# A change to a kernel

A Trainium2 kernel in Tile for eight cores. Each change is traced through the code before it is run; then its result is given, and at the end why.

## The inputs

From the reference program:

~~~python
kernel_name = 'mk_prb_d1_jaxref_r4_b81d77'
~~~

The reference program's inputs, by name, type and shape, before any split over the cores:

~~~text
L0_attn_tokens: bfloat16 [16, 512, 256]
L0_attn_Wqg: bfloat16 [256, 1280]
L0_attn_Wkv: bfloat16 [256, 1280]
L0_attn_Wout: bfloat16 [1024, 256]
L0_ffn_router_weight: bfloat16 [16, 256]
L0_ffn_e_bias: bfloat16 [16]
L0_ffn_gate_w: bfloat16 [16, 128, 256]
L0_ffn_up_w: bfloat16 [16, 128, 256]
L0_ffn_down_w: bfloat16 [16, 256, 128]
L0_ffn_sh_gate_w: bfloat16 [256, 256]
L0_ffn_sh_up_w: bfloat16 [256, 256]
L0_ffn_sh_down_w: bfloat16 [256, 256]
~~~

## The kernel

This version passes the check below.

~~~python
import numpy as np
import concourse.bass as bass
import concourse.tile as tile
from concourse import mybir
from concourse.kernels.custom_comms.mesh import tile_mesh_allgather_device
BF = mybir.dt.bfloat16
F32 = mybir.dt.float32
ALU = mybir.AluOpType
AF = mybir.ActivationFunctionType
AX = mybir.AxisListType
def input_shard_spec():
    return {"L0_attn_tokens": (("core_a", "core_b", "hbm"), None, None)}
def _consts():
    c = np.zeros((128, 128 + 32 + 2 + 2 + 16 + 128), np.float32)
    c[:, :128] = np.eye(128)
    for p in range(128):
        hh = p // 16
        par, s = hh % 2, hh // 2
        for m in range(2):
            c[p, 128 + 16 * m + 8 * par + 4 * m + s] = 1.0
        c[p, 160 + p // 64] = 1.0
        c[p, 162 + par] = 1.0
    for g in range(4):
        for h in range(4):
            c[:, 164 + 4 * g + h] = 1.0 if h < g else 0.0
    c[:, 180:308] = 1.0
    c[:, 180:308:16] = 0.0
    return c
def kernel(tc, ins, outs):
    nc = tc.nc
    x = ins["L0_attn_tokens"]
    Wqg = ins["L0_attn_Wqg"]
    Wkv = ins["L0_attn_Wkv"]
    Wout = ins["L0_attn_Wout"]
    out = outs[0]
    V, S, P, T = nc.vector, nc.scalar, nc.gpsimd, nc.tensor
    NB, TB, NT = 2, 4, 8
    NE = 18
    ctab = nc.inline_tensor(_consts())
    fT_dram = nc.dram_tensor("fT_dram", [NB, 2, 8, 512], BF)
    cT_dram = nc.dram_tensor("cT_dram", [16, 1024], BF)
    import contextlib
    with contextlib.ExitStack() as ctx:
        def pool(name, bufs, **k):
            return ctx.enter_context(tc.tile_pool(name=name, bufs=bufs, **k))
        cp = pool("const", 1)
        wp = pool("w", 1)
        pp = pool("work", 2)
        ps_sim = pool("pssim", 2, space=bass.MemoryType.PSUM)
        ps_gu = pool("psgu", 2, space=bass.MemoryType.PSUM)
        ps_ag = pool("psag", 1, space=bass.MemoryType.PSUM)
        ps_ac = pool("psac", 1, space=bass.MemoryType.PSUM)
        x_sb = cp.tile([128, NT, 256], BF, name="x_sb")
        xv = x.rearrange("b (t p) c -> p (b t) c", p=128)
        cst = cp.tile([128, 308], F32, name="cst")
        wqg = pp.tile([128, 2, 16, 80], BF, name="wqg", tag="vs")
        wkv = wp.tile([128, 2, 16, 80], BF, name="wkv")
        bias_bc = cp.tile([128, 16], BF, name="bias_bc")
        nc.sync.dma_start(out=x_sb[:, 0:2, :], in_=xv[:, 0:2, :])
        nc.scalar.dma_start(out=x_sb[:, 2:4, :], in_=xv[:, 2:4, :])
        nc.sync.dma_start(out=cst[:], in_=ctab[:, :])
        nc.gpsimd.dma_start(out=wkv[:], in_=Wkv.rearrange("(k p) (h d) -> p k h d", p=128, d=80))
        nc.gpsimd.dma_start(out=wqg[:], in_=Wqg.rearrange("(k p) (h d) -> p k h d", p=128, d=80))
        nc.sync.dma_start(out=x_sb[:, 4:8, :], in_=xv[:, 4:8, :])
        nc.sync.dma_start(out=bias_bc[:], in_=ins["L0_ffn_e_bias"][:].partition_broadcast(128))
        rwT = cp.tile([128, 2, 16], BF, name="rwT")
        nc.sync.dma_start_transpose(rwT[:], ins["L0_ffn_router_weight"][:, :])
        xraw = pp.tile([128, 2, 1024], BF, name="xraw", tag="fbc")
        nc.sync.dma_start_transpose(xraw[:], x.rearrange("b n c -> (b n) c"))
        gT = wp.tile([128, 2, NE * 128], BF, name="gT")
        uT = wp.tile([128, 2, NE * 128], BF, name="uT")
        dT = wp.tile([128, NE, 256], BF, name="dT")
        gw = ins["L0_ffn_gate_w"].rearrange("e i h -> (e i) h")
        uw = ins["L0_ffn_up_w"].rearrange("e i h -> (e i) h")
        dw = ins["L0_ffn_down_w"].rearrange("e h i -> (e h) i")
        nc.sync.dma_start_transpose(gT[:, :, 2048:2304], ins["L0_ffn_sh_gate_w"][:, :])
        nc.sync.dma_start_transpose(uT[:, :, 2048:2304], ins["L0_ffn_sh_up_w"][:, :])
        nc.sync.dma_start_transpose(gT[:, :, 0:2048], gw)
        nc.sync.dma_start_transpose(uT[:, :, 0:2048], uw)
        nc.sync.dma_start_transpose(dT[:, 0:16, :].rearrange("p e h -> p (e h)"), dw)
        nc.sync.dma_start_transpose(dT[:, 16:18, :], ins["L0_ffn_sh_down_w"][:, :])
        wo = wp.tile([128, 8, 256], BF, name="wo")
        wov = Wout.rearrange("(i c par d) n -> c par d i n", c=2, par=2, d=64)
        for c in range(2):
            for par in range(2):
                nc.sync.dma_start(out=wo[64 * c:64 * c + 64, 4 * par:4 * par + 4, :], in_=wov[c, par])
        warm = cp.tile([128, 1], F32, name="warm")
        V.memset(warm[:], 0.0)
        S.activation(warm[:], warm[:], AF.Silu)
        ident = cp.tile([128, 128], BF, name="ident")
        V.tensor_copy(ident[:], cst[:, 0:128])
        sel = cp.tile([128, 34], BF, name="sel")
        V.tensor_copy(sel[:], cst[:, 128:162])
        ones = cp.tile([128, 128], BF, name="ones")
        V.memset(ones[:], 1.0)
        mask = [cst[:, 162:163], cst[:, 163:164]]
        tri = cst[:, 164:180]
        scan0 = cst[:, 180:308]
        wq = cp.tile([128, 2, 256], BF, name="wq")
        wk = cp.tile([128, 2, 256], BF, name="wk")
        wg = wp.tile([128, 2, 2, 512], BF, name="wg")
        for k in range(2):
            P.tensor_copy(wq[:, k, :].rearrange("p (h d) -> p h d", d=16), wqg[:, k, :, 0:16])
            P.tensor_copy(wk[:, k, :].rearrange("p (h d) -> p h d", d=16), wkv[:, k, :, 0:16])
            for par in range(2):
                P.tensor_copy(wg[:, k, par, :].rearrange("p (h d) -> p h d", d=64), wqg[:, k, par::2, 16:80])
        I32 = mybir.dt.int32
        def rsqrt(y, xin, n):
            t = pp.tile([128, n], F32, name="nt%d" % n)
            V.tensor_scalar(t[:].bitcast(I32), xin.bitcast(I32), 1, None, ALU.arith_shift_right)
            V.tensor_scalar(y.bitcast(I32), t[:].bitcast(I32), -1.0, 1597463007.0, ALU.mult, ALU.add)
            for _ in range(2):
                V.tensor_tensor(t[:], y, y, ALU.mult)
                V.scalar_tensor_tensor(t[:], t[:], -0.5, xin, ALU.mult, ALU.mult)
                V.scalar_tensor_tensor(y, t[:], 1.5, y, ALU.add, ALU.mult)
        mv = cp.tile([128, NT, 2], F32, name="mv")
        rstd = cp.tile([128, NT], F32, name="rstd")
        vare = cp.tile([128, NT], F32, name="vare")
        xnT = cp.tile([128, 2, 1024], BF, name="xnT")
        for b in range(NB):
            ts4 = slice(4 * b, 4 * b + 4)
            for t in range(4 * b, 4 * b + 4):
                st = pp.tile([128, 6], F32, name="st")
                V.bn_stats(st[:], x_sb[:, t, :])
                V.bn_aggr(mv[:, t, :], st[:])
            V.tensor_scalar(vare[:, ts4], mv[:, ts4, 1], 1e-5, None, ALU.add)
            rsqrt(rstd[:, ts4], vare[:, ts4], 4)
            for t in range(4 * b, 4 * b + 4):
                xn = pp.tile([128, 256], BF, name="xn")
                V.tensor_scalar(xn[:], x_sb[:, t, :], mv[:, t, 0:1], rstd[:, t:t + 1], ALU.subtract, ALU.mult)
                pt = ps_gu.tile([128, 2, 128], BF, name="pt", tag="gu")
                for k in range(2):
                    T.transpose(pt[:, k, :], xn[:, k * 128:(k + 1) * 128], ident[:])
                S.copy(xnT[:, :, t * 128:(t + 1) * 128], pt[:])
        def router():
            lg = ps_gu.tile([128, NT + 1, 16], F32, name="lg", tag="gu")
            for t in range(NT):
                for k in range(2):
                    T.matmul(lg[:, t, :], xraw[:, k, t * 128:(t + 1) * 128], rwT[:, k, :], start=(k == 0), stop=(k == 1))
            for k in range(2):
                T.matmul(lg[:, NT, :], ones[:], rwT[:, k, :], start=(k == 0), stop=(k == 1))
            n = [0]
            def r3(a, b_=16):
                n[0] += 1
                return cp.tile([128, NT, a, b_] if b_ != 16 else [128, NT, a], F32, name="rt%d" % n[0])
            lgs = cp.tile([128, NT + 1, 16], F32, name="lgs")
            V.tensor_copy(lgs[:], lg[:])
            a0 = r3(16)
            V.tensor_tensor(a0[:], mv[:, :, 0:1].broadcast_to([128, NT, 16]), lgs[:, NT:NT + 1, :].broadcast_to([128, NT, 16]), ALU.mult)
            V.tensor_tensor(a0[:], lgs[:, 0:NT, :], a0[:], ALU.subtract)
            V.tensor_tensor(a0[:], a0[:], rstd[:].unsqueeze(2).broadcast_to([128, NT, 16]), ALU.mult)
            th = r3(16)
            S.activation(th[:], a0[:], AF.Tanh, scale=0.5)
            sc = r3(16)
            V.tensor_scalar(sc[:], th[:], 0.5, 0.5, ALU.mult, ALU.add)
            sb_ = r3(16)
            V.tensor_tensor(sb_[:], sc[:], bias_bc[:].unsqueeze(1).broadcast_to([128, NT, 16]), ALU.add)
            s4 = sb_[:].rearrange("p t (g e) -> p t g e", e=4)
            mx, mn = r3(4, 2), r3(4, 2)
            V.tensor_tensor(mx[:], s4[:, :, :, 0:2], s4[:, :, :, 2:4], ALU.max)
            V.tensor_tensor(mn[:], s4[:, :, :, 0:2], s4[:, :, :, 2:4], ALU.min)
            t1, t2, t3 = r3(4, 1), r3(4, 1), r3(4, 1)
            V.tensor_tensor(t1[:], mx[:, :, :, 0:1], mx[:, :, :, 1:2], ALU.max)
            V.tensor_tensor(t2[:], mx[:, :, :, 0:1], mx[:, :, :, 1:2], ALU.min)
            V.tensor_tensor(t3[:], mn[:, :, :, 0:1], mn[:, :, :, 1:2], ALU.max)
            V.tensor_tensor(t2[:], t2[:], t3[:], ALU.max)
            V.tensor_tensor(t1[:], t1[:], t2[:], ALU.add)
            gs = t1[:].rearrange("p t g o -> p t (g o)")
            ga = gs.unsqueeze(2).broadcast_to([128, NT, 4, 4])
            gb = gs.unsqueeze(3).broadcast_to([128, NT, 4, 4])
            gt, ge = r3(4, 4), r3(4, 4)
            V.tensor_tensor(gt[:], ga, gb, ALU.is_gt)
            V.tensor_tensor(ge[:], ga, gb, ALU.is_equal)
            V.tensor_tensor(ge[:].rearrange("p t g h -> p t (g h)"), ge[:].rearrange("p t g h -> p t (g h)"), tri.unsqueeze(1).broadcast_to([128, NT, 16]), ALU.mult)
            V.tensor_tensor(gt[:], gt[:], ge[:], ALU.add)
            rk = r3(4, 1)
            V.tensor_reduce(rk[:].rearrange("p t g o -> p (t g o)"), gt[:].rearrange("p t g h -> p (t g) h"), AX.X, ALU.add)
            V.tensor_scalar(rk[:], rk[:], 1.5, None, ALU.is_lt)
            ms = r3(16)
            V.tensor_tensor(ms[:].rearrange("p t (g e) -> p t g e", e=4), s4, rk[:].broadcast_to([128, NT, 4, 4]), ALU.mult)
            m8 = r3(8)
            for t in range(NT):
                V.max(m8[:, t, :], ms[:, t, :])
            thr = m8[:, :, 3:4].broadcast_to([128, NT, 16])
            sg, se = r3(16), r3(16)
            V.tensor_tensor(sg[:], ms[:], thr, ALU.is_gt)
            V.tensor_tensor(se[:], ms[:], thr, ALU.is_equal)
            need = cp.tile([128, NT], F32, name="need")
            V.tensor_reduce(need[:], sg[:], AX.X, ALU.add)
            V.tensor_scalar(need[:], need[:], -1.0, 4.5, ALU.mult, ALU.add)
            pe = r3(16)
            V.tensor_tensor_scan(pe[:].rearrange("p t e -> p (t e)"), scan0, se[:].rearrange("p t e -> p (t e)"), 0.0, ALU.mult, ALU.add)
            V.tensor_tensor(pe[:], pe[:], need[:].unsqueeze(2).broadcast_to([128, NT, 16]), ALU.is_lt)
            V.tensor_tensor(se[:], se[:], pe[:], ALU.mult)
            V.tensor_tensor(sg[:], sg[:], se[:], ALU.add)
            V.tensor_tensor(sc[:], sc[:], sg[:], ALU.mult)
            sm = cp.tile([128, NT], F32, name="sm")
            V.tensor_reduce(sm[:], sc[:], AX.X, ALU.add)
            V.tensor_scalar(sm[:], sm[:], 1e-20, None, ALU.add)
            V.reciprocal(sm[:], sm[:])
            V.tensor_scalar(sm[:], sm[:], 2.5, None, ALU.mult)
            cb = cp.tile([128, NT, 16], BF, name="cb")
            V.tensor_tensor(cb[:], sc[:], sm[:].unsqueeze(2).broadcast_to([128, NT, 16]), ALU.mult)
            cT = ps_gu.tile([16, 1024], BF, name="cT", tag="gu")
            for t in range(NT):
                T.transpose(cT[:, t * 128:(t + 1) * 128], cb[:, t, :], ident[:])
            cTs = cp.tile([16, 1024], BF, name="cTs")
            V.tensor_copy(cTs[:], cT[:])
            nc.sync.dma_start(out=cT_dram[:, :], in_=cTs[:])
        rr = [0]
        def evac(out_, in_):
            rr[0] += 1
            if rr[0] % 2:
                S.copy(out_, in_)
            else:
                V.tensor_copy(out_, in_)
        st_ = {}
        def proj_qk(b):
            cols = slice(512 * b, 512 * b + 512)
            qT = pp.tile([128, 2, 512], BF, name="qT")
            kT = [pp.tile([128, 2, 512], BF, name="kT%d" % i) for i in range(2)]
            qsq = pp.tile([128, 2, 512], BF, name="qsq", bufs=1)
            ksq = pp.tile([128, 2, 512], BF, name="ksq", bufs=1)
            for m in range(2):
                pk = ps_sim.tile([128, 2, 512], F32, name="pk", tag="sim")
                for w, i in ((wq, 0), (wk, 1)):
                    for k in range(2):
                        T.matmul(pk[:, i, :], w[:, k, m * 128:(m + 1) * 128], xnT[:, k, cols], start=(k == 0), stop=(k == 1))
                S.copy(qT[:, m, :], pk[:, 0, :])
                S.activation(ksq[:, m, :], pk[:, 1, :], AF.Square)
                V.tensor_scalar(kT[0][:, m, :], pk[:, 1, :], mask[0], None, ALU.mult)
                V.tensor_scalar(kT[1][:, m, :], pk[:, 1, :], mask[1], None, ALU.mult)
                P.tensor_tensor(qsq[:, m, :], qT[:, m, :], qT[:, m, :], ALU.mult)
            ss = ps_gu.tile([128, 2, TB, 16], F32, name="ss", tag="gu")
            for i, sq in ((0, qsq), (1, ksq)):
                for t in range(TB):
                    for m in range(2):
                        T.matmul(ss[:, i, t, :], sq[:, m, t * 128:(t + 1) * 128], sel[:, 16 * m:16 * m + 16], start=(m == 0), stop=(m == 1))
            nrm = pp.tile([128, 3, TB * 16], F32, name="nrm")
            V.tensor_copy(nrm[:, 0:2, :], ss[:].rearrange("p i t h -> p i (t h)"))
            st_[b] = dict(qT=qT, kT=kT, nrm=nrm)
        def proj_v(b):
            vs = pp.tile([128, TB, 1024], BF, name="vs")
            nrm = st_[b]["nrm"]
            vrs = []
            for t in range(TB):
                toks = slice(512 * b + 128 * t, 512 * b + 128 * t + 128)
                pv = ps_sim.tile([128, 2, 512], F32, name="pv", tag="sim")
                for par in range(2):
                    for k in range(2):
                        T.matmul(pv[:, par, :], xnT[:, k, toks], wkv[:, k, par::2, 16:80], start=(k == 0), stop=(k == 1))
                vr = pp.tile([128, 1024], BF, name="vr", tag="at", bufs=10)
                S.copy(vr[:], pv[:].rearrange("p a d -> p (a d)"))
                vq = pp.tile([128, 16, 64], BF, name="vq", tag="at", bufs=10)
                V.tensor_tensor(vq[:].rearrange("p h d -> p (h d)"), vr[:], vr[:], ALU.mult)
                V.tensor_reduce(nrm[:, 2, 16 * t:16 * t + 16], vq[:], AX.X, ALU.add)
                vrs.append(vr)
            V.tensor_scalar(nrm[:], nrm[:], 1e-24, None, ALU.max)
            ry = pp.tile([128, 3, TB * 16], F32, name="ry")
            rsqrt(ry[:].rearrange("p i n -> p (i n)"), nrm[:].rearrange("p i n -> p (i n)"), 192)
            rr2 = pp.tile([128, 2, TB * 16], F32, name="rr2")
            V.tensor_tensor(rr2[:], ry[:, 0:2, :], ry[:, 0:2, :], ALU.mult)
            V.tensor_tensor(ry[:, 2, :], ry[:, 2, :], rr2[:, 1, :], ALU.mult)
            for t in range(TB):
                V.tensor_tensor(vs[:, t, :].rearrange("p (h d) -> p h d", d=64), vrs[t][:].rearrange("p (h d) -> p h d", d=64),
                                ry[:, 2, 16 * t:16 * t + 16].unsqueeze(2).broadcast_to([128, 16, 64]), ALU.mult)
            st_[b]["vs"] = vs
            st_[b]["sq"] = rr2[:, 0, :].rearrange("p (t h) -> p t h", h=16)
        def proj_g(b, pr):
            cols = slice(512 * b, 512 * b + 512)
            par, i = pr // 4, pr % 4
            pg = ps_gu.tile([128, 512], F32, name="pg", tag="gu")
            for k in range(2):
                T.matmul(pg[:], wg[:, k, par, 128 * i:128 * i + 128], xnT[:, k, cols], start=(k == 0), stop=(k == 1))
            sl = pp.tile([128, 512], BF, name="sl")
            S.activation(sl[:], pg[:], AF.Silu)
            G = pp.tile([128, 512], BF, name="G", bufs=3)
            S.activation(G[:], sl[:], AF.Tanh)
            return G
        hs = {}
        late = []
        cbc = {}
        def moe(b, e):
            cols = slice(512 * b, 512 * b + 512)
            if e < 16 and e % 2 == 0:
                cb4 = pp.tile([128, 2, 512], BF, name="cb4", bufs=3)
                nc.sync.dma_start(out=cb4[:], in_=cT_dram[e:e + 2, cols].partition_broadcast(128))
                cbc[b] = cb4
            pgu = [ps_gu.tile([128, 512], F32, name="pgu", tag="gu") for _ in range(2)]
            for w, p_ in ((gT, pgu[0]), (uT, pgu[1])):
                for k in range(2):
                    T.matmul(p_[:], w[:, k, e * 128:(e + 1) * 128], xnT[:, k, cols], start=(k == 0), stop=(k == 1))
            sg = pp.tile([128, 512], BF, name="sgm")
            S.activation(sg[:], pgu[0][:], AF.Silu)
            h = pp.tile([128, 512], BF, name="h", bufs=20)
            if e < 16:
                tt = pp.tile([128, 512], BF, name="tt")
                V.tensor_tensor(tt[:], pgu[1][:], sg[:], ALU.mult)
                late.append(P.tensor_tensor(h[:], tt[:], cbc[b][:, e % 2, :], ALU.mult))
            else:
                V.tensor_tensor(h[:], pgu[1][:], sg[:], ALU.mult)
            hs[b, e] = h
        kinds = "CBBCBCBBCB"
        kc = [0]
        def attn_par(b, par, fill):
            s = st_[b]
            qT, kT, vs = s["qT"], s["kT"][par], s["vs"]
            if par == 0:
                s["o1"] = pp.tile([128, 8, 512], BF, name="o1", bufs=1)
            o1 = s["o1"]
            rsq = pp.tile([128, 4, 512], BF, name="rsq", bufs=1)
            for m in range(2):
                at = {}
                for j in range(TB):
                    for a in range(2):
                        pst = ps_sim.tile([128, 2, 512], F32, name="pst", tag="sim")
                        for c in range(2):
                            r = slice(32 * (2 * a + c), 32 * (2 * a + c) + 32)
                            T.matmul(pst[:, c, :], kT[r, m, j * 128:(j + 1) * 128], qT[r, m, :], start=True, stop=True)
                        A_ = pp.tile([128, 2, 512], BF, name="at", tag="at", bufs=10)
                        kind = kinds[kc[0] % len(kinds)]
                        kc[0] += 1
                        rl = pp.tile([128, 2, 512], BF, name="rl", bufs=4)
                        if kind in "AD":
                            V.tensor_scalar(rl[:], pst[:], 0.0, None, ALU.max)
                        else:
                            S.activation(rl[:], pst[:], AF.Relu)
                        (V if kind in "AB" else P).tensor_tensor(A_[:], rl[:], rl[:], ALU.mult)
                        at[j, a] = A_
                    fill()
                for a in range(2):
                    pr = 4 * par + 2 * m + a
                    G = proj_g(b, pr)
                    pa = ps_ag.tile([128, 512], F32, name="pa")
                    for j in range(TB):
                        for c in range(2):
                            T.matmul(pa[64 * c:64 * c + 64, :], vs[:, j, (2 * pr + c) * 64:(2 * pr + c) * 64 + 64], at[j, a][:, c, :],
                                     start=(j == 0), stop=(j == TB - 1))
                    S.activation(rsq[:, 2 * m + a, :], pa[:], AF.Square)
                    V.tensor_tensor(o1[:, pr, :], pa[:], G[:], ALU.mult)
            sr = ps_gu.tile([128, TB, 4, 2], F32, name="sr", tag="gu")
            for t in range(TB):
                for i in range(4):
                    T.matmul(sr[:, t, i, :], rsq[:, i, t * 128:(t + 1) * 128], sel[:, 32:34], start=True, stop=True)
            sq = s["sq"][:, :, 8 * par:8 * par + 8]
            n0 = pp.tile([128, TB, 8], F32, name="n0")
            V.tensor_scalar(n0[:], sr[:].rearrange("p t i c -> p t (i c)"), 1e-37, None, ALU.max)
            y_ = pp.tile([128, TB, 8], F32, name="y_")
            rsqrt(y_[:].rearrange("p t i -> p (t i)"), n0[:].rearrange("p t i -> p (t i)"), 32)
            V.tensor_tensor(n0[:], n0[:], y_[:], ALU.mult)
            V.tensor_tensor(n0[:], n0[:], sq, ALU.mult)
            tn = pp.tile([128, TB, 8], F32, name="tn")
            S.activation(tn[:], n0[:], AF.Tanh)
            V.scalar_tensor_tensor(y_[:], sq, 1e12, y_[:], ALU.mult, ALU.min)
            Fb = pp.tile([128, TB, 8], BF, name="Fb")
            V.tensor_tensor(Fb[:], y_[:], tn[:], ALU.mult)
            fT = ps_gu.tile([8, 512], BF, name="fT", tag="gu")
            for t in range(TB):
                T.transpose(fT[:, t * 128:(t + 1) * 128], Fb[:, t, :], ident[:])
            fTs = pp.tile([8, 512], BF, name="fTs")
            V.tensor_copy(fTs[:], fT[:])
            nc.sync.dma_start(out=fT_dram[b, par], in_=fTs[:])
            fbc = pp.tile([128, 4, 512], BF, name="fbc", tag="fbc")
            for c in range(2):
                nc.sync.dma_start(out=fbc[64 * c:64 * c + 64, :, :], in_=fT_dram[b, par, c::2, :].partition_broadcast(64))
            for i in range(4):
                (V if i % 2 else P).tensor_tensor(o1[:, 4 * par + i, :], o1[:, 4 * par + i, :], fbc[:, i, :], ALU.mult)
        fin = {}
        def down(b, t):
            if t == 0:
                fin[b] = cp.tile([128, TB, 256], BF, name="fin%d" % b)
            pc = ps_ac.tile([128, 256], F32, name="pc")
            tk = slice(t * 128, t * 128 + 128)
            for e in range(NE):
                T.matmul(pc[:], hs[b, e][:, tk], dT[:, e, :], start=(e == 0), stop=False)
            for i in range(8):
                T.matmul(pc[:], st_[b]["o1"][:, i, tk], wo[:, i, :], start=False, stop=(i == 7))
            V.tensor_tensor(fin[b][:, t, :], pc[:], x_sb[:, 4 * b + t, :], ALU.add)
        gat = nc.dram_tensor("gat", [8, 128, TB * 256], BF)
        ev = [pp.tile([128, 8, 256], BF, name="ev1", bufs=4) for _ in range(TB)]
        ov = out.rearrange("(r b) (t p) c -> b p r t c", b=NB, p=128)
        def send(cc, sem, dst, src):
            inc = cc.remote_dma_broadcast_einops(dst, src, remote_sem=sem, repeat="R p f -> S p R f")
            cc.wait_inc(sem, inc, acquire=[dst])
        proj_qk(0)
        proj_v(0)
        todo = [(b, e) for b in range(NB) for e in [16, 17] + list(range(16))]
        def fill():
            if todo:
                moe(*todo.pop(0))
        fill()
        fill()
        router()
        attn_par(0, 0, fill)
        proj_qk(1)
        proj_v(1)
        attn_par(0, 1, fill)
        while todo and todo[0][0] == 0:
            fill()
        with tc.collective(replica_groups=[list(range(8))], shared_outs=[gat[:, :, :]] + [e_[:] for e_ in ev], sems=1 + TB) as cc:
            tc.add_manual_dep(cc.barrier_signals[0], late[12].ins.name, mybir.DependencyInfo(mybir.DependencyClass.NoSync, mybir.DependencyReason.DATA), reason="late entry")
            for t in range(TB):
                down(0, t)
            inc = cc.remote_dma_broadcast_einops(gat[:, :, :], fin[0][:].rearrange("p t c -> p (t c)"), remote_sem=cc.sems[0], repeat="R p f -> S R p f")
            cc.wait_inc(cc.sems[0], inc, acquire=[gat[:, :, :]])
            for r in range(8):
                nc.sync.dma_start(out=ov[0, :, r, :, :], in_=gat[r].rearrange("p (t c) -> p t c", c=256))
            attn_par(1, 0, fill)
            attn_par(1, 1, fill)
            while todo:
                fill()
            for t in range(TB):
                down(1, t)
                send(cc, cc.sems[1 + t], ev[t][:], fin[1][:, t, :])
                nc.sync.dma_start(out=ov[1, :, :, t, :], in_=ev[t][:])
~~~

## The check

Each version is built for the chip and then run in the instruction-level simulator with its race detector on. The run must end, and the outputs must be finite and agree with the reference within bounds. A version can fail by a data race, a semaphore race, a deadlock, NaN or inf, wrong values, a read of memory that it has not written, or a refusal by the build. The simulator fills memory that was never written with NaN and refuses most reads of bytes that still belong to an earlier tile. Tile gives a tile its slot at its first write; tiles of one tag take their slots in the order in which the code first writes them, while other ready work may be reordered; a deadlock over slots is found when the kernel is built.

## Change 1, to the kernel above

~~~diff
--- before.py
+++ after.py
@@ -1,3 +1,4 @@
+import ml_dtypes
 import numpy as np
 import concourse.bass as bass
 import concourse.tile as tile
@@ -11,7 +12,8 @@
 def input_shard_spec():
     return {"L0_attn_tokens": (("core_a", "core_b", "hbm"), None, None)}
 def _consts():
-    c = np.zeros((128, 128 + 32 + 2 + 2 + 16 + 128), np.float32)
+    c = np.zeros((128, 674), np.float32)
+    f = np.zeros((128, 146), np.float32)
     c[:, :128] = np.eye(128)
     for p in range(128):
         hh = p // 16
@@ -19,13 +21,16 @@
         for m in range(2):
             c[p, 128 + 16 * m + 8 * par + 4 * m + s] = 1.0
         c[p, 160 + p // 64] = 1.0
-        c[p, 162 + par] = 1.0
+        f[p, par] = 1.0
     for g in range(4):
         for h in range(4):
-            c[:, 164 + 4 * g + h] = 1.0 if h < g else 0.0
-    c[:, 180:308] = 1.0
-    c[:, 180:308:16] = 0.0
-    return c
+            f[:, 2 + 4 * g + h] = 1.0 if h < g else 0.0
+    f[:, 18:146] = 1.0
+    f[:, 18:146:16] = 0.0
+    for i in range(4):
+        for p in range(128):
+            c[2 * i + p // 64, 162 + 128 * i + p] = 1.0
+    return c.astype(ml_dtypes.bfloat16), f
 def kernel(tc, ins, outs):
     nc = tc.nc
     x = ins["L0_attn_tokens"]
@@ -36,7 +41,9 @@
     V, S, P, T = nc.vector, nc.scalar, nc.gpsimd, nc.tensor
     NB, TB, NT = 2, 4, 8
     NE = 18
-    ctab = nc.inline_tensor(_consts())
+    cc_, ff_ = _consts()
+    ctab = nc.inline_tensor(cc_, name="ctab")
+    ftab = nc.inline_tensor(ff_, name="ftab")
     fT_dram = nc.dram_tensor("fT_dram", [NB, 2, 8, 512], BF)
     cT_dram = nc.dram_tensor("cT_dram", [16, 1024], BF)
     import contextlib
@@ -50,22 +57,26 @@
         ps_gu = pool("psgu", 2, space=bass.MemoryType.PSUM)
         ps_ag = pool("psag", 1, space=bass.MemoryType.PSUM)
         ps_ac = pool("psac", 1, space=bass.MemoryType.PSUM)
+        def small(shape, dtype, name):
+            return ps_ag.tile(shape, dtype, name=name, tag="ag")
         x_sb = cp.tile([128, NT, 256], BF, name="x_sb")
         xv = x.rearrange("b (t p) c -> p (b t) c", p=128)
-        cst = cp.tile([128, 308], F32, name="cst")
+        cst = cp.tile([128, 674], BF, name="cst")
+        fst = cp.tile([128, 146], F32, name="fst")
         wqg = pp.tile([128, 2, 16, 80], BF, name="wqg", tag="vs")
-        wkv = wp.tile([128, 2, 16, 80], BF, name="wkv")
+        wkv = pp.tile([128, 2, 16, 80], BF, name="wkv", tag="evk", bufs=1)
         bias_bc = cp.tile([128, 16], BF, name="bias_bc")
         nc.sync.dma_start(out=x_sb[:, 0:2, :], in_=xv[:, 0:2, :])
         nc.scalar.dma_start(out=x_sb[:, 2:4, :], in_=xv[:, 2:4, :])
         nc.sync.dma_start(out=cst[:], in_=ctab[:, :])
+        nc.sync.dma_start(out=fst[:], in_=ftab[:, :])
         nc.gpsimd.dma_start(out=wkv[:], in_=Wkv.rearrange("(k p) (h d) -> p k h d", p=128, d=80))
         nc.gpsimd.dma_start(out=wqg[:], in_=Wqg.rearrange("(k p) (h d) -> p k h d", p=128, d=80))
         nc.sync.dma_start(out=x_sb[:, 4:8, :], in_=xv[:, 4:8, :])
         nc.sync.dma_start(out=bias_bc[:], in_=ins["L0_ffn_e_bias"][:].partition_broadcast(128))
         rwT = cp.tile([128, 2, 16], BF, name="rwT")
         nc.sync.dma_start_transpose(rwT[:], ins["L0_ffn_router_weight"][:, :])
-        xraw = pp.tile([128, 2, 1024], BF, name="xraw", tag="fbc")
+        xraw = pp.tile([128, 2, 1024], BF, name="xraw", tag="fbc", bufs=1)
         nc.sync.dma_start_transpose(xraw[:], x.rearrange("b n c -> (b n) c"))
         gT = wp.tile([128, 2, NE * 128], BF, name="gT")
         uT = wp.tile([128, 2, NE * 128], BF, name="uT")
@@ -87,15 +98,14 @@
         warm = cp.tile([128, 1], F32, name="warm")
         V.memset(warm[:], 0.0)
         S.activation(warm[:], warm[:], AF.Silu)
-        ident = cp.tile([128, 128], BF, name="ident")
-        V.tensor_copy(ident[:], cst[:, 0:128])
-        sel = cp.tile([128, 34], BF, name="sel")
-        V.tensor_copy(sel[:], cst[:, 128:162])
+        ident = cst[:, 0:128]
+        sel = cst[:, 128:162]
         ones = cp.tile([128, 128], BF, name="ones")
         V.memset(ones[:], 1.0)
-        mask = [cst[:, 162:163], cst[:, 163:164]]
-        tri = cst[:, 164:180]
-        scan0 = cst[:, 180:308]
+        e8 = cst[0:8, 162:674].rearrange("p (i c) -> p i c", c=128)
+        mask = [fst[:, 0:1], fst[:, 1:2]]
+        tri = fst[:, 2:18]
+        scan0 = fst[:, 18:146]
         wq = cp.tile([128, 2, 256], BF, name="wq")
         wk = cp.tile([128, 2, 256], BF, name="wk")
         wg = wp.tile([128, 2, 2, 512], BF, name="wg")
@@ -117,7 +127,7 @@
         rstd = cp.tile([128, NT], F32, name="rstd")
         vare = cp.tile([128, NT], F32, name="vare")
         xnT = cp.tile([128, 2, 1024], BF, name="xnT")
-        for b in range(NB):
+        def ln(b):
             ts4 = slice(4 * b, 4 * b + 4)
             for t in range(4 * b, 4 * b + 4):
                 st = pp.tile([128, 6], F32, name="st")
@@ -130,10 +140,10 @@
                 V.tensor_scalar(xn[:], x_sb[:, t, :], mv[:, t, 0:1], rstd[:, t:t + 1], ALU.subtract, ALU.mult)
                 pt = ps_gu.tile([128, 2, 128], BF, name="pt", tag="gu")
                 for k in range(2):
-                    T.transpose(pt[:, k, :], xn[:, k * 128:(k + 1) * 128], ident[:])
+                    T.transpose(pt[:, k, :], xn[:, k * 128:(k + 1) * 128], ident)
                 S.copy(xnT[:, :, t * 128:(t + 1) * 128], pt[:])
         def router():
-            lg = ps_gu.tile([128, NT + 1, 16], F32, name="lg", tag="gu")
+            lg = small([128, NT + 1, 16], F32, "lg")
             for t in range(NT):
                 for k in range(2):
                     T.matmul(lg[:, t, :], xraw[:, k, t * 128:(t + 1) * 128], rwT[:, k, :], start=(k == 0), stop=(k == 1))
@@ -201,12 +211,17 @@
             V.tensor_scalar(sm[:], sm[:], 2.5, None, ALU.mult)
             cb = cp.tile([128, NT, 16], BF, name="cb")
             V.tensor_tensor(cb[:], sc[:], sm[:].unsqueeze(2).broadcast_to([128, NT, 16]), ALU.mult)
-            cT = ps_gu.tile([16, 1024], BF, name="cT", tag="gu")
-            for t in range(NT):
-                T.transpose(cT[:, t * 128:(t + 1) * 128], cb[:, t, :], ident[:])
-            cTs = cp.tile([16, 1024], BF, name="cTs")
-            V.tensor_copy(cTs[:], cT[:])
-            nc.sync.dma_start(out=cT_dram[:, :], in_=cTs[:])
+            cbt.append(cb)
+        cbt = []
+        def turn(dst, src, n):
+            tT = small([n, 512], BF, "tT")
+            for t in range(4):
+                T.transpose(tT[:, t * 128:(t + 1) * 128], src(t), ident)
+            S.copy(dst[:], tT[:])
+        def router2(b):
+            cTs = pp.tile([16, 512], BF, name="cTs")
+            turn(cTs, lambda t: cbt[0][:, 4 * b + t, :], 16)
+            nc.sync.dma_start(out=cT_dram[:, 512 * b:512 * b + 512], in_=cTs[:])
         rr = [0]
         def evac(out_, in_):
             rr[0] += 1
@@ -219,8 +234,8 @@
             cols = slice(512 * b, 512 * b + 512)
             qT = pp.tile([128, 2, 512], BF, name="qT")
             kT = [pp.tile([128, 2, 512], BF, name="kT%d" % i) for i in range(2)]
-            qsq = pp.tile([128, 2, 512], BF, name="qsq", bufs=1)
-            ksq = pp.tile([128, 2, 512], BF, name="ksq", bufs=1)
+            qk2 = pp.tile([128, 2, 2, 512], BF, name="qk2", tag="ev2", bufs=1)
+            qsq, ksq = qk2[:, 0], qk2[:, 1]
             for m in range(2):
                 pk = ps_sim.tile([128, 2, 512], F32, name="pk", tag="sim")
                 for w, i in ((wq, 0), (wk, 1)):
@@ -231,7 +246,7 @@
                 V.tensor_scalar(kT[0][:, m, :], pk[:, 1, :], mask[0], None, ALU.mult)
                 V.tensor_scalar(kT[1][:, m, :], pk[:, 1, :], mask[1], None, ALU.mult)
                 P.tensor_tensor(qsq[:, m, :], qT[:, m, :], qT[:, m, :], ALU.mult)
-            ss = ps_gu.tile([128, 2, TB, 16], F32, name="ss", tag="gu")
+            ss = small([128, 2, TB, 16], F32, "ss")
             for i, sq in ((0, qsq), (1, ksq)):
                 for t in range(TB):
                     for m in range(2):
@@ -239,22 +254,23 @@
             nrm = pp.tile([128, 3, TB * 16], F32, name="nrm")
             V.tensor_copy(nrm[:, 0:2, :], ss[:].rearrange("p i t h -> p i (t h)"))
             st_[b] = dict(qT=qT, kT=kT, nrm=nrm)
-        def proj_v(b):
-            vs = pp.tile([128, TB, 1024], BF, name="vs")
+        def proj_v(b, t):
+            if t == 0:
+                st_[b]["vs"] = pp.tile([128, TB, 1024], BF, name="vs")
+            vs = st_[b]["vs"]
             nrm = st_[b]["nrm"]
-            vrs = []
-            for t in range(TB):
-                toks = slice(512 * b + 128 * t, 512 * b + 128 * t + 128)
-                pv = ps_sim.tile([128, 2, 512], F32, name="pv", tag="sim")
-                for par in range(2):
-                    for k in range(2):
-                        T.matmul(pv[:, par, :], xnT[:, k, toks], wkv[:, k, par::2, 16:80], start=(k == 0), stop=(k == 1))
-                vr = pp.tile([128, 1024], BF, name="vr", tag="at", bufs=10)
-                S.copy(vr[:], pv[:].rearrange("p a d -> p (a d)"))
-                vq = pp.tile([128, 16, 64], BF, name="vq", tag="at", bufs=10)
-                V.tensor_tensor(vq[:].rearrange("p h d -> p (h d)"), vr[:], vr[:], ALU.mult)
-                V.tensor_reduce(nrm[:, 2, 16 * t:16 * t + 16], vq[:], AX.X, ALU.add)
-                vrs.append(vr)
+            toks = slice(512 * b + 128 * t, 512 * b + 128 * t + 128)
+            pv = ps_sim.tile([128, 2, 512], F32, name="pv", tag="sim")
+            for par in range(2):
+                for k in range(2):
+                    T.matmul(pv[:, par, :], xnT[:, k, toks], wkv[:, k, par::2, 16:80], start=(k == 0), stop=(k == 1))
+            S.copy(vs[:, t, :], pv[:].rearrange("p a d -> p (a d)"))
+            vq = pp.tile([128, 16, 64], BF, name="vq", bufs=1)
+            (V if t % 2 else P).tensor_tensor(vq[:].rearrange("p h d -> p (h d)"), vs[:, t, :], vs[:, t, :], ALU.mult)
+            V.tensor_reduce(nrm[:, 2, 16 * t:16 * t + 16], vq[:], AX.X, ALU.add)
+        def norm_v(b):
+            vs = st_[b]["vs"]
+            nrm = st_[b]["nrm"]
             V.tensor_scalar(nrm[:], nrm[:], 1e-24, None, ALU.max)
             ry = pp.tile([128, 3, TB * 16], F32, name="ry")
             rsqrt(ry[:].rearrange("p i n -> p (i n)"), nrm[:].rearrange("p i n -> p (i n)"), 192)
@@ -262,9 +278,8 @@
             V.tensor_tensor(rr2[:], ry[:, 0:2, :], ry[:, 0:2, :], ALU.mult)
             V.tensor_tensor(ry[:, 2, :], ry[:, 2, :], rr2[:, 1, :], ALU.mult)
             for t in range(TB):
-                V.tensor_tensor(vs[:, t, :].rearrange("p (h d) -> p h d", d=64), vrs[t][:].rearrange("p (h d) -> p h d", d=64),
-                                ry[:, 2, 16 * t:16 * t + 16].unsqueeze(2).broadcast_to([128, 16, 64]), ALU.mult)
-            st_[b]["vs"] = vs
+                v3 = vs[:, t, :].rearrange("p (h d) -> p h d", d=64)
+                (V if t % 2 == 0 else P).tensor_tensor(v3, v3, ry[:, 2, 16 * t:16 * t + 16].unsqueeze(2).broadcast_to([128, 16, 64]), ALU.mult)
             st_[b]["sq"] = rr2[:, 0, :].rearrange("p (t h) -> p t h", h=16)
         def proj_g(b, pr):
             cols = slice(512 * b, 512 * b + 512)
@@ -292,7 +307,7 @@
                     T.matmul(p_[:], w[:, k, e * 128:(e + 1) * 128], xnT[:, k, cols], start=(k == 0), stop=(k == 1))
             sg = pp.tile([128, 512], BF, name="sgm")
             S.activation(sg[:], pgu[0][:], AF.Silu)
-            h = pp.tile([128, 512], BF, name="h", bufs=20)
+            h = pp.tile([128, 512], BF, name="h", bufs=24)
             if e < 16:
                 tt = pp.tile([128, 512], BF, name="tt")
                 V.tensor_tensor(tt[:], pgu[1][:], sg[:], ALU.mult)
@@ -302,43 +317,43 @@
             hs[b, e] = h
         kinds = "CBBCBCBBCB"
         kc = [0]
-        def attn_par(b, par, fill):
+        def sim(b, par, m, a, j):
             s = st_[b]
-            qT, kT, vs = s["qT"], s["kT"][par], s["vs"]
-            if par == 0:
-                s["o1"] = pp.tile([128, 8, 512], BF, name="o1", bufs=1)
-            o1 = s["o1"]
-            rsq = pp.tile([128, 4, 512], BF, name="rsq", bufs=1)
-            for m in range(2):
-                at = {}
-                for j in range(TB):
-                    for a in range(2):
-                        pst = ps_sim.tile([128, 2, 512], F32, name="pst", tag="sim")
-                        for c in range(2):
-                            r = slice(32 * (2 * a + c), 32 * (2 * a + c) + 32)
-                            T.matmul(pst[:, c, :], kT[r, m, j * 128:(j + 1) * 128], qT[r, m, :], start=True, stop=True)
-                        A_ = pp.tile([128, 2, 512], BF, name="at", tag="at", bufs=10)
-                        kind = kinds[kc[0] % len(kinds)]
-                        kc[0] += 1
-                        rl = pp.tile([128, 2, 512], BF, name="rl", bufs=4)
-                        if kind in "AD":
-                            V.tensor_scalar(rl[:], pst[:], 0.0, None, ALU.max)
-                        else:
-                            S.activation(rl[:], pst[:], AF.Relu)
-                        (V if kind in "AB" else P).tensor_tensor(A_[:], rl[:], rl[:], ALU.mult)
-                        at[j, a] = A_
-                    fill()
-                for a in range(2):
-                    pr = 4 * par + 2 * m + a
-                    G = proj_g(b, pr)
-                    pa = ps_ag.tile([128, 512], F32, name="pa")
-                    for j in range(TB):
-                        for c in range(2):
-                            T.matmul(pa[64 * c:64 * c + 64, :], vs[:, j, (2 * pr + c) * 64:(2 * pr + c) * 64 + 64], at[j, a][:, c, :],
-                                     start=(j == 0), stop=(j == TB - 1))
-                    S.activation(rsq[:, 2 * m + a, :], pa[:], AF.Square)
-                    V.tensor_tensor(o1[:, pr, :], pa[:], G[:], ALU.mult)
-            sr = ps_gu.tile([128, TB, 4, 2], F32, name="sr", tag="gu")
+            qT, kT = s["qT"], s["kT"][par]
+            pst = ps_sim.tile([128, 2, 512], F32, name="pst", tag="sim")
+            for c in range(2):
+                r = slice(32 * (2 * a + c), 32 * (2 * a + c) + 32)
+                T.matmul(pst[:, c, :], kT[r, m, j * 128:(j + 1) * 128], qT[r, m, :], start=True, stop=True)
+            A_ = pp.tile([128, 2, 512], BF, name="at", bufs=10)
+            kind = kinds[kc[0] % len(kinds)]
+            kc[0] += 1
+            rl = pp.tile([128, 2, 512], BF, name="rl", bufs=3)
+            if kind in "AD":
+                V.tensor_scalar(rl[:], pst[:], 0.0, None, ALU.max)
+            else:
+                S.activation(rl[:], pst[:], AF.Relu)
+            (V if kind in "AB" else P).tensor_tensor(A_[:], rl[:], rl[:], ALU.mult)
+            return A_
+        def aggr(b, par, m, a, at):
+            s = st_[b]
+            if par == 0 and m == 0 and a == 0:
+                s["o1"] = pp.tile([128, 8, 512], BF, name="o1")
+            if m == 0 and a == 0:
+                s["rsq", par] = pp.tile([128, 4, 512], BF, name="rsq", bufs=1)
+            o1, rsq, vs = s["o1"], s["rsq", par], s["vs"]
+            pr = 4 * par + 2 * m + a
+            G = proj_g(b, pr)
+            pa = ps_ag.tile([128, 512], F32, name="pa", tag="ag")
+            for j in range(TB):
+                for c in range(2):
+                    T.matmul(pa[64 * c:64 * c + 64, :], vs[:, j, (2 * pr + c) * 64:(2 * pr + c) * 64 + 64], at[j][:, c, :],
+                             start=(j == 0), stop=(j == TB - 1))
+            S.activation(rsq[:, 2 * m + a, :], pa[:], AF.Square)
+            V.tensor_tensor(o1[:, pr, :], pa[:], G[:], ALU.mult)
+        def fac(b, par):
+            s = st_[b]
+            rsq = s["rsq", par]
+            sr = small([128, TB, 4, 2], F32, "sr")
             for t in range(TB):
                 for i in range(4):
                     T.matmul(sr[:, t, i, :], rsq[:, i, t * 128:(t + 1) * 128], sel[:, 32:34], start=True, stop=True)
@@ -354,62 +369,122 @@
             V.scalar_tensor_tensor(y_[:], sq, 1e12, y_[:], ALU.mult, ALU.min)
             Fb = pp.tile([128, TB, 8], BF, name="Fb")
             V.tensor_tensor(Fb[:], y_[:], tn[:], ALU.mult)
-            fT = ps_gu.tile([8, 512], BF, name="fT", tag="gu")
-            for t in range(TB):
-                T.transpose(fT[:, t * 128:(t + 1) * 128], Fb[:, t, :], ident[:])
+            s["Fb", par] = Fb
+        def fac2(b, par, last):
+            s = st_[b]
+            Fb, o1 = s["Fb", par], s["o1"]
             fTs = pp.tile([8, 512], BF, name="fTs")
-            V.tensor_copy(fTs[:], fT[:])
+            if not last:
+                turn(fTs, lambda t: Fb[:, t, :], 8)
+            else:
+                fT = ps_gu.tile([8, 512], BF, name="fT", tag="gu")
+                for t in range(TB):
+                    T.transpose(fT[:, t * 128:(t + 1) * 128], Fb[:, t, :], ident)
+                V.tensor_copy(fTs[:], fT[:])
+                for i in range(4):
+                    fp = ps_gu.tile([128, 512], F32, name="fp", tag="gu")
+                    T.matmul(fp[:], e8[:, i, :], fTs[:], start=True, stop=True)
+                    V.tensor_tensor(o1[:, 4 * par + i, :], o1[:, 4 * par + i, :], fp[:], ALU.mult)
+                return
             nc.sync.dma_start(out=fT_dram[b, par], in_=fTs[:])
-            fbc = pp.tile([128, 4, 512], BF, name="fbc", tag="fbc")
+            fbc = pp.tile([128, 4, 512], BF, name="fbc", tag="fbc", bufs=1)
             for c in range(2):
                 nc.sync.dma_start(out=fbc[64 * c:64 * c + 64, :, :], in_=fT_dram[b, par, c::2, :].partition_broadcast(64))
             for i in range(4):
-                (V if i % 2 else P).tensor_tensor(o1[:, 4 * par + i, :], o1[:, 4 * par + i, :], fbc[:, i, :], ALU.mult)
+                P.tensor_tensor(o1[:, 4 * par + i, :], o1[:, 4 * par + i, :], fbc[:, i, :], ALU.mult)
         fin = {}
-        def down(b, t):
+        def down_e(b, t, pc):
+            tk = slice(t * 128, t * 128 + 128)
+            for e in range(NE):
+                T.matmul(pc, hs[b, e][:, tk], dT[:, e, :], start=(e == 0), stop=False)
+        def down_o(b, t, pc, i0, i1):
+            tk = slice(t * 128, t * 128 + 128)
+            for i in range(i0, i1):
+                T.matmul(pc, st_[b]["o1"][:, i, tk], wo[:, i, :], start=False, stop=(i == 7))
+        def down_f(b, t, pc):
             if t == 0:
                 fin[b] = cp.tile([128, TB, 256], BF, name="fin%d" % b)
-            pc = ps_ac.tile([128, 256], F32, name="pc")
-            tk = slice(t * 128, t * 128 + 128)
-            for e in range(NE):
-                T.matmul(pc[:], hs[b, e][:, tk], dT[:, e, :], start=(e == 0), stop=False)
-            for i in range(8):
-                T.matmul(pc[:], st_[b]["o1"][:, i, tk], wo[:, i, :], start=False, stop=(i == 7))
-            V.tensor_tensor(fin[b][:, t, :], pc[:], x_sb[:, 4 * b + t, :], ALU.add)
+            V.tensor_tensor(fin[b][:, t, :], pc, x_sb[:, 4 * b + t, :], ALU.add)
+        pcs = {}
+        def d0a(t):
+            pcs[t] = ps_ac.tile([128, 256], F32, name="pc")[:]
+            down_e(0, t, pcs[t])
+        def d0b(t):
+            down_o(0, t, pcs[t], 0, 8)
+            down_f(0, t, pcs[t])
         gat = nc.dram_tensor("gat", [8, 128, TB * 256], BF)
-        ev = [pp.tile([128, 8, 256], BF, name="ev1", bufs=4) for _ in range(TB)]
         ov = out.rearrange("(r b) (t p) c -> b p r t c", b=NB, p=128)
         def send(cc, sem, dst, src):
             inc = cc.remote_dma_broadcast_einops(dst, src, remote_sem=sem, repeat="R p f -> S p R f")
             cc.wait_inc(sem, inc, acquire=[dst])
+        def attention(b, fillers):
+            order = [(par, m, a) for par in range(2) for m in range(2) for a in range(2)]
+            total = sum(c for c, _ in fillers) or 1.0
+            done = 0.0
+            later = []
+            n = 0
+            for par, m, a in order:
+                at = {}
+                for j in range(TB):
+                    at[j] = sim(b, par, m, a, j)
+                    n += 1
+                    while fillers and done < total * n / 32:
+                        c, f = fillers.pop(0)
+                        f()
+                        done += c
+                    for item in [l for l in later if l[0] <= n]:
+                        later.remove(item)
+                        item[1]()
+                later.append((n + 2, lambda par=par, m=m, a=a, at=at: aggr(b, par, m, a, at)))
+                if (m, a) == (1, 1):
+                    later.append((n + 3, lambda par=par: fac(b, par)))
+                    later.append((n + 6, lambda par=par: fac2(b, par, b == 1 and par == 1)))
+            while fillers:
+                fillers.pop(0)[1]()
+            return [l[1] for l in later]
+        ln(0)
         proj_qk(0)
-        proj_v(0)
-        todo = [(b, e) for b in range(NB) for e in [16, 17] + list(range(16))]
-        def fill():
-            if todo:
-                moe(*todo.pop(0))
-        fill()
-        fill()
-        router()
-        attn_par(0, 0, fill)
-        proj_qk(1)
-        proj_v(1)
-        attn_par(0, 1, fill)
-        while todo and todo[0][0] == 0:
-            fill()
+        moe(0, 16)
+        for t in range(TB):
+            proj_v(0, t)
+        norm_v(0)
+        moe(0, 17)
+        f0 = [(1.5, lambda: ln(1)), (0.5, router), (2.0, lambda: proj_qk(1)), (0.4, lambda: router2(0)), (0.4, lambda: router2(1))]
+        f0 += [(1.05, lambda e=e: moe(0, e)) for e in range(8)]
+        for t in range(TB):
+            f0.append((1.05, lambda t=t: proj_v(1, t)))
+            f0.append((1.05, lambda t=t: moe(0, 8 + t)))
+        f0.append((0.3, lambda: norm_v(1)))
+        f0 += [(1.05, lambda e=e: moe(0, e)) for e in range(12, 16)]
+        rest = attention(0, f0)
+        ev = [pp.tile([128, 8, 256], BF, name="ev%d" % t, tag=tg, bufs=1) for t, tg in enumerate(["ev0", "ev1", "ev2", "evk"])]
         with tc.collective(replica_groups=[list(range(8))], shared_outs=[gat[:, :, :]] + [e_[:] for e_ in ev], sems=1 + TB) as cc:
             tc.add_manual_dep(cc.barrier_signals[0], late[12].ins.name, mybir.DependencyInfo(mybir.DependencyClass.NoSync, mybir.DependencyReason.DATA), reason="late entry")
+            def gather0():
+                inc = cc.remote_dma_broadcast_einops(gat[:, :, :], fin[0][:].rearrange("p t c -> p (t c)"), remote_sem=cc.sems[0], repeat="R p f -> S R p f")
+                cc.wait_inc(cc.sems[0], inc, acquire=[gat[:, :, :]])
+            def store0():
+                for r in range(8):
+                    nc.sync.dma_start(out=ov[0, :, r, :, :], in_=gat[r].rearrange("p (t c) -> p t c", c=256))
+            m1 = [(1.05, lambda e=e: moe(1, e)) for e in [16, 17] + list(range(16))]
+            f1 = [(0.1, r) for r in rest] + m1[:4]
             for t in range(TB):
-                down(0, t)
-            inc = cc.remote_dma_broadcast_einops(gat[:, :, :], fin[0][:].rearrange("p t c -> p (t c)"), remote_sem=cc.sems[0], repeat="R p f -> S R p f")
-            cc.wait_inc(cc.sems[0], inc, acquire=[gat[:, :, :]])
-            for r in range(8):
-                nc.sync.dma_start(out=ov[0, :, r, :, :], in_=gat[r].rearrange("p (t c) -> p t c", c=256))
-            attn_par(1, 0, fill)
-            attn_par(1, 1, fill)
-            while todo:
-                fill()
+                f1 += [(2.5, lambda t=t: d0a(t)), m1[4 + 2 * t], (1.1, lambda t=t: d0b(t)), m1[5 + 2 * t]]
+            f1 += [(0.0, gather0)] + m1[12:16] + [(0.0, store0)] + m1[16:]
+            rest = attention(1, f1)
+            ptile = [ps_sim.tile([128, 2, 512], F32, name="pcl", tag="sim") for _ in range(2)]
+            pcl = [ptile[t // 2][:, t % 2, 0:256] for t in range(TB)]
+            rest[0]()
+            for t in range(2):
+                down_e(1, t, pcl[t])
+            rest[1]()
+            for t in range(2, 4):
+                down_e(1, t, pcl[t])
             for t in range(TB):
-                down(1, t)
+                down_o(1, t, pcl[t], 0, 4)
+            rest[2]()
+            for t in range(TB):
+                down_o(1, t, pcl[t], 4, 8)
+                down_f(1, t, pcl[t])
                 send(cc, cc.sems[1 + t], ev[t][:], fin[1][:, t, :])
                 nc.sync.dma_start(out=ov[1, :, :, t, :], in_=ev[t][:])
~~~

### Trace

1. The hunks, in order.
- `_consts` returns a bf16 table of 674 columns and an fp32 table of 146; `cst` and `fst` hold them.
- `wkv` moves to tag `evk`, and `fbc` drops to one slot.
- `ident`, `sel` and `e8` become views of `cst`; `mask`, `tri` and `scan0` become views of `fst`.
- The layer norm becomes `ln(b)`. `lg`, `ss`, `sr`, `tT` and `pa` share one PSUM tag, `ag`.
- The router's transpose splits into `router2(b)`, which writes half the columns of `cT_dram`.
- `qsq` and `ksq` become `qk2`, tag `ev2`. `proj_v` works in place in `vs`; `norm_v` is split off.
- `h` gets 24 slots, `rl` 3, `o1` 2.
- Attention splits into `sim`, `aggr`, `fac`, `fac2`, driven by a filler list. `down` splits in three, and `ev` takes tags `ev0`, `ev1`, `ev2`, `evk`.

2. Constants. The old columns 0:162 keep their places. `f` has masks at 0:2, `tri` at 2:18, `scan0` at 18:146, matching the views. `e8` is rows 0:8, columns 162:674, written at `c[2 * i + p // 64, 162 + 128 * i + p]`. All values are 0 or 1, exact in bf16. The mask scalars stay fp32. Every view has its bytes from the two DMAs.

3. Does `e8` reproduce the old broadcast? `fp[p]` for index i is row 2i + p//64 of `fTs`. The DMA route takes `fT_dram[b, par, c::2, :]`, whose i-th row is 2i + c, into partitions 64c onward. These are the same rows. The matmul has K=8, bf16 on both sides, and 512 fp32 columns, one bank. VectorE then reads one PSUM input (`fp`) and one SBUF input, which is legal. Closed.

4. PSUM. `sim` is 2 slots of two banks, `gu` 2, `ag` 1, `ac` 1: eight banks. `lg` needs 576 bytes and `tT` 1024. At the end, `pcl` puts t=0,1 in the two banks of `ptile[0]` and t=2,3 in those of `ptile[1]`. Each accumulation group has a bank to itself. The Trainium skill's PSUM page says a starting matmul clears the written bits over its whole bank, so interleaving `down_o` over t is harmless. `pc` alone occupies `ac` between `d0a(t)` and `d0b(t)`, so its group also stays whole.

5. SBUF in bytes per partition.
- Const: 4096 + 1348 + 584 + 100 + 256 + 2048 + 128 + 4096 + 576 + 6400 (router) + 320 + 4096 = 24048.
- Weights: 3·9216 + 2·4096 = 35840.
- Work: `vs` 16384, `evk` 5120, `fbc` 4096, `st` and `nt` tiles 1920, `xn` 1024, `qT` and `kT` 12288, `ev2` 4096, `nrm` 1536, `vq` 2048, `ry` and `rr2` 2560, `sl` and `G` 5120, `cb4` 6144, `sgm` and `tt` 4096, `h` 24576, `at` 20480, `rl` 6144, `o1` 16384, `rsq` 4096, small ones about 900, `fTs` and `cTs` 4096, `ev0` and `ev1` 8192. The sum is about 151300.
- Total: about 211190, plus under 150 of padding. The skill's usable figure of about 208 KiB is 212992. It fits by some 1.6 KB. The old version sums to about 210810 by the same method, so growth is under 400 bytes.

6. Filler order for b=0. The total weight is 26.1, or 0.816 per `sim`. n=1 runs `ln(1)`, n=2 `router`, n=3 `proj_qk(1)`, n=5 `router2(0)`, n=6 `router2(1)` and then `moe(0, 0)`. So `mv` and `rstd` are complete before `router`, and `cT_dram` is written before the first `cb4` load; Tile records that read after write. `cbt` is defined before any call. `xraw` is read at n=2, before `fac2(0,0)` at n=22 takes the single `fbc` slot.

7. Deferred work. Group g ends at n=4g, and its `aggr` runs at n=4g+2, so at most six `at` tiles of ten are held. For par 0, `fac` runs at 19 and `fac2` at 22. The next `rsq` is first written by the `aggr` at 22, after `fac` has read the old one. At n=32 three items are left, thresholds 34, 35 and 38, so `rest[0..2]` exist. They lead `f1`, whose quota is 33.6/32 = 1.05; at n=1 all three run, before any `d0b`.

8. `proj_v` in place. ScalarE writes `vs[:, t, :]`; the square goes to `vq`, then `norm_v` scales `vs` element on element. GpSimd touches only SBUF. `vs(1)` takes the slot of `wqg`, which only the early Pool copies read. `norm_v(1)` precedes every `aggr(1, ...)`. Closed.

9. `h` slots: can they deadlock? b=0 holds 18 of 24. `m1[0..3]` and then `m1[4]`, `m1[5]` at t=0 fill 24. `m1[6]` at t=1 is the 25th and needs one of b=0's `h` slots, all of which are read last in `down_e(0, 3)`; that stands later in the code, in `d0a(3)`. So the Pool write of `m1[6]` waits on later work. Does that later work wait on it? `m1[7]` takes the second `tt`; `m1[8]`'s `tt` blocks and holds both `gu` slots, so `m1[9]` and later `pg` tiles block too.

10. `d0b(1)`, `d0a(2)`, `d0b(2)` and `d0a(3)` use only `pc` in `ac`, `hs[0, *]`, `o1(0)`, `dT`, `wo`, `x_sb` and `fin`. `o1(0)` finished through `rest`, ahead of all this. None needs `gu`, `tt`, `h`, `cb4` or `at`. Since ready work may pass a blocked first write of another tag, `d0a(3)` runs, b=0's `h` slots free up and `m1[6]` proceeds. There is no cycle. The passage costs time only, if the scheduler passes blocked work as stated.

11. `cb4`, three slots: e6's load needs e0's slot, whose readers are `m1[2]` and `m1[3]`, both with slots. Only e10 waits for e4 and e5, after the release. No cycle.

12. `ev` reuse. `ev[3]` takes the bytes of `wkv`, last read by `proj_v(1, 3)`; `ev[2]` those of `qk2(1)`, last read by the `ss` matmuls. Both are in `attention(0)`, ahead of the collective. Could a peer write early? The `ev` tiles are named in `shared_outs`, and peers wait for the ready signals. How the signal waits for the old tiles' release is in unprinted lines. The remote sends also come only after the peers' own `down_f(1, t)`, near the end, and the gather before them needs every core past entry. `late[12]` is still moe(0,12), since `late` is appended in e order.

13. Tail. `down_o(1, t, 0..4)` needs the par 0 half of `o1`, scaled by `fac2(1, 0)`; columns 4..8 follow `rest[2]`. `fT` and the four `fp` tiles cycle through two `gu` slots, each freed by VectorE. Each semaphore `1 + t` has one send and one wait.

14. Weighing. No fault was met. The riskiest new accesses are the remote writes to `ev[2]` and `ev[3]` over `qk2` and `wkv`, held back by `shared_outs=[gat[:, :, :]] + [e_[:] for e_ in ev]`. Next is the 25th `h` tile, closed by `d0a` using only `ac`. Left-over risk is a deadlock there or a race on the reused bytes. The forecast is a pass.

Verdict before the run: it passes the check (chance of passing: 77 in 100).

### Result

The version passed the check.

## Why change 1 passed

A near version read memory that it had not written, or went out of bounds:

~~~text
concourse.bass_interp.WorkerFailure: Worker process crashed during simulation: 1 (exit code 1), 2 (exit code 1), 3 (exit code 1), 4 (exit code 1), 5 (exit code 1), 6 (exit code 1), 7 (exit code 1), 8 (exit code 1)
Worker 1 raised RuntimeError: Attempt to read data for sbuf tensor mv_164 (id: 23) accessed memory that's partially uninitialized
(The other workers' errors are in this exception's `raised`, and on stderr.)
~~~

From that version to this one (the hunks that bear on the fault; 8 others are left out):

~~~diff
--- before.py
+++ after.py
@@ -455,5 +450,5 @@
         norm_v(0)
         moe(0, 17)
-        f0 = [(0.5, router), (1.5, lambda: ln(1)), (2.0, lambda: proj_qk(1)), (0.4, lambda: router2(0)), (0.4, lambda: router2(1))]
+        f0 = [(1.5, lambda: ln(1)), (0.5, router), (2.0, lambda: proj_qk(1)), (0.4, lambda: router2(0)), (0.4, lambda: router2(1))]
         f0 += [(1.05, lambda e=e: moe(0, e)) for e in range(8)]
         for t in range(TB):
~~~

The weak point is the split of the layer norm. `router` reads `mv[:, :, 0:1]` and `rstd[:]` over all eight token tiles, but `ln(b)` fills only four, `ts4 = slice(4 * b, 4 * b + 4)`. In the kernel before the change, `for b in range(NB):` ran both halves ahead of `router()`. After it only `ln(0)` runs up front, and `ln(1)` is a filler.

The near version's list began `(0.5, router), (1.5, lambda: ln(1))`. Code order decides the dependencies Tile records, so the router's first read of `mv` met tiles 4 to 7 with no writer before it: "sbuf tensor mv_164 (id: 23) accessed memory that's partially uninitialized". "Partially" fits four written tiles and four unwritten. The reading instruction is not named; the multiply into `a0` from `mv` is the likely one.

Here the list begins `(1.5, lambda: ln(1)), (0.5, router)`. The total is 26.1, or 0.816 per `sim`, so `ln(1)` is taken at n=1 and `router` at n=2. `proj_qk(1)`, which reads the second half of `xnT`, follows at n=3. The deciding rule, that a read must stand after the write it needs in traced order, comes from the code and the checker's stated refusal of unwritten memory.

On a chip. No chip run of this version is shown, and a pass in the simulator leaves that open.

The trace in hindsight. The forecast was right. Step 6 decided it: it ran the filler quota by hand and found `ln(1)` at n=1 and `router` at n=2, so `mv` and `rstd` are complete.

Step 9 is false where it says `m1[8]` "holds both `gu` slots". Its Silu reads `pgu[0]` into a free `sgm` slot, which releases that bank; only `pgu[1]` stays held. The second slot serves the `pg` of the `aggr` at n=18, which so does not block, and then `m1[9]` (n=20), whose own `pgu[1]` fills it, so the blocking comes one expert later and step 10 stands.

The byte sums recount correctly. The pass settles that the build found space and no slot deadlock. Step 10 leaned on the scheduler passing blocked work, and step 12 on unprinted lines for the ready signal.

To carry over. When a setup loop is split into per-batch calls and moved into a scheduled filler list, check that every consumer reading the whole buffer stands after the last partial writer in the order the list is run.
